# A change to a kernel

A Trainium2 kernel in raw Bass. Each change is traced through the code before it is run; then its result is given, and at the end why.

## The inputs

The reference program's inputs, by name, type and shape:

~~~text
L0_attn_x: float32 [2, 2048, 256]
L0_attn_Wq: float32 [256, 256]
L0_attn_bq: float32 [256]
L0_attn_Wk: float32 [256, 256]
L0_attn_bk: float32 [256]
L0_attn_Wv: float32 [256, 256]
L0_attn_bv: float32 [256]
L0_attn_Wo: float32 [256, 256]
L0_attn_bo: float32 [256]
L0_ffn_w1: float32 [8, 256, 128]
L0_ffn_b1: float32 [8, 128]
L0_ffn_w2: float32 [8, 128, 256]
L0_ffn_b2: float32 [8, 256]
L0_ffn_centroids: float32 [8, 256]
L0_ffn_w_route: float32 [8, 256]
L0_c: float32 [2, 256]
L0_wmod: float32 [256, 1536]
~~~

## The kernel

This version passes the check below. Parts that the changes do not touch are left out, as marked.

~~~python
import math
import concourse.bass as bass
from concourse import mybir
from contextlib import ExitStack
F32 = mybir.dt.float32
F32R = mybir.dt.float32r
ALU = mybir.AluOpType
ACT = mybir.ActivationFunctionType
AXX = mybir.AxisListType.X
P = 128
LN_EPS = 1e-5
DEN_EPS = 1e-6
NORM_EPS2 = 1e-24
GATE_MIN = 0.25
class Unit:
    def __init__(self, it, h, n_units, per_batch):
        self.it, self.h, self.n_units, self.per_batch = it, h, n_units, per_batch
    def plus(self, d):
        k = self.h + d
        return Unit(self.it + k // 2 if k // 2 else self.it, k % 2, self.n_units, self.per_batch)
    def __bool__(self):
        return not isinstance(self.it, int) or 0 <= 2 * self.it + self.h < self.n_units
    def nth(self, i):
        return isinstance(self.it, int) and 2 * self.it + self.h == i
    def count(self, n=1, c=0):
        return self.it * (2 * n) + (self.h * n + c)
    def tile(self, t):
        return self.it * 4 + (2 * self.h + t)
    def batch(self):
        return self.it // (self.per_batch // 2)
def wait(eng, sem, value):
    if isinstance(value, int) and value <= 0:
        return
    eng.wait_ge(sem, value)
MODROW_STEPS = 8
N_SMALL = 5
def adaln_block(nc, x, wqkvT, rows, cols, woT, w1, w2, b2, cT, wmod, out):
    S, E = x.shape
    B = cT.shape[1]
    NE, _, HID = w1.shape
    NC = E // P
    NT = S // P
    NU = NT // 2
    UPB = NU // B
    D = 16
    NH = E // D
    assert NC == 2 and HID == P and NE == 8 and B == 2 and UPB % 2 == 0 and NU >= 8
    NP = NE // 2
    ctx = ExitStack()
    with ctx:
        def sb(name, shape, dt=F32):
            return ctx.enter_context(nc.sbuf_tensor(name, shape, dt))
        def sem(name):
            return ctx.enter_context(nc.semaphore(name))
        def unit(u):
            return Unit(u // 2, u % 2, NU, UPB)
        def pipeline(eng, step, start, loop_from, loop_to, stop=NU):
            for u in range(start, loop_from):
                step(unit(u))
            with eng.Fori(loop_from // 2, loop_to // 2) as it:
                for h in range(2):
                    step(Unit(it, h, NU, UPB))
            for u in range(loop_to, stop):
                step(unit(u))
# ... lines 65 to 92 left out
        hid = sb("hid", [P, 2, 2, 2 * P])
        hid_g = sb("hid_g", [P, 2, 2, 2 * P])
        hid_hi = sb("hid_hi", [P, 2, 2, 2 * P], F32R)
        hid_lo = sb("hid_lo", [P, 2, 2, 2 * P], F32R)
        before = [m[:, :, :, :].rearrange("p s j n -> p (s j n)") for m in (hid, hid_g, hid_hi)]
        rows_raw, b2_raw = before[0][0:33, 0:3 * E], before[0][0:48, 3 * E:4 * E]
        bqk_raw, bo_raw = rows_raw[:, 0:2 * E], rows_raw[:, 2 * E:3 * E]
# ... lines 100 to 161 left out
        bank = [ctx.enter_context(nc.psum_tensor(f"bank{i}", [P, 512], F32)) for i in range(8)]
# ... lines 163 to 174 left out
        w_hi_done = sem("w_hi_done"); w_ready = sem("w_ready")
        small_step = sem("small_step")
        bo_ready = sem("bo_ready"); ga_bo_ready = sem("ga_bo_ready"); a_bo = sem("a_bo")
        small_ready = sem("small_ready"); bqk_step = sem("bqk_step"); bqk_ready = sem("bqk_ready")
        a_st = sem("a_st"); a_stats = sem("a_stats"); a_pow = sem("a_pow"); a_rstd = sem("a_rstd")
        a_xn = sem("a_xn"); a_tp = sem("a_tp"); a_hf = sem("a_hf"); a_hi = sem("a_hi"); a_lo = sem("a_lo")
        a_qk = sem("a_qk"); a_v = sem("a_v"); a_exp = sem("a_exp"); a_vs = sem("a_vs"); a_neg = sem("a_neg")
        a_fm = sem("a_fm"); a_ks = sem("a_ks"); a_kst = sem("a_kst"); a_kv = sem("a_kv"); a_acc = sem("a_acc")
        acc_zero = sem("acc_zero")
        f_ksum = sem("f_ksum"); f_ksrow = sem("f_ksrow"); f_step = sem("f_step"); f_kvm = sem("f_kvm")
        f_m = sem("f_m"); f_m_read = sem("f_m_read"); f_ready = sem("f_ready")
        o_prod = sem("o_prod"); o_den = sem("o_den"); o_z = sem("o_z"); o_qz = sem("o_qz"); o_tp = sem("o_tp")
        o_hi = sem("o_hi"); o_lo = sem("o_lo"); o_y = sem("o_y"); o_x1 = sem("o_x1")
        e_st = sem("e_st"); e_stats = sem("e_stats"); e_rstd = sem("e_rstd"); e_xc = sem("e_xc")
        e_h = sem("e_h"); e_sq = sem("e_sq"); e_n2 = sem("e_n2"); e_rn = sem("e_rn")
        e_tp = sem("e_tp"); e_hi = sem("e_hi"); e_lo = sem("e_lo")
        e_route = sem("e_route"); e_lgs = sem("e_lgs"); e_lgT = sem("e_lgT"); e_gstep = sem("e_gstep")
        e_shift = sem("e_shift"); e_gexp = sem("e_gexp"); e_gnat = sem("e_gnat"); e_gTp = sem("e_gTp")
        e_gT = sem("e_gT")
        e_f1 = sem("e_f1"); e_gb = sem("e_gb"); e_gelu = sem("e_gelu"); e_mul = sem("e_mul")
        e_hhi = sem("e_hhi"); e_hlo = sem("e_hlo"); e_f2 = sem("e_f2"); e_yg = sem("e_yg"); e_y = sem("e_y")
        met_v = sem("met_v"); met_g = sem("met_g"); met_t = sem("met_t")
        def wait_alone(eng, met, on, value):
            wait(eng, on, value)
            if not isinstance(value, int):
                eng.sem_inc(met, 1)
        block = ctx.enter_context(nc.Block())
        @block.sync
        def _(sp):
            def load_x(it, h):
                t = it * 4 + 2 * h
                wait(sp, x_in[h], it * 16)
                sp.dma_start(x_sb[:, bass.ds(t, 2), :], x_tiles[:, bass.ds(t, 2), :]).then_inc(x_in[h], 16)
            x_tiles = x.rearrange("(t p) e -> p t e", p=P)
            out_tiles = out.rearrange("(t p) e -> p t e", p=P)
            small = [(rows_raw[0:1, :], rows), (rows_raw[32:33, :], rows), (cols_sb[:, :], cols),
                     (b2_raw[0:2 * NE, :], b2), (b2_raw[32:32 + 2 * NE, :], b2)]
            assert len(small) == N_SMALL
            load_x(0, 0)
            sp.dma_start(wqkv_raw[:, :, :], wqkvT.rearrange("(c p) n -> p c n", p=P)).then_inc(d_qkv, 16)
            for to, of in small:
                sp.dma_start(to, of).then_inc(d_small, 16)
            load_x(0, 1)
            load_x(1, 0)
            load_x(1, 1)
            sp.dma_start(w1_raw[:, 0, :, :], w1[:, 0:P, :].rearrange("e p j -> p e j")).then_inc(d_w, 16)
            sp.dma_start(w1_raw[:, 1, :, :], w1[:, P:2 * P, :].rearrange("e p j -> p e j")).then_inc(d_w, 16)
            sp.dma_start(w2_raw, w2.rearrange("e p d -> p e d")).then_inc(d_w, 16)
            sp.dma_start(wo_sb[:, :, :], woT.rearrange("(c p) n -> p c n", p=P)).then_inc(d_wo, 16)
            with sp.Fori(2, NU // 2) as it:
                for h in range(2):
                    load_x(it, h)
            def store(u):
                wait(sp, e_y, u.count(1, 1))
                sp.dma_start(out_tiles[:, bass.ds(u.tile(0), 2), :],
                             x_sb[:, bass.ds(u.tile(0), 2), :]).then_inc(y_out[u.h], 16)
            pipeline(sp, store, 0, 2, NU - 2)
            for h in range(2):
                sp.wait_ge(y_out[h], 16 * (NU // 2))
        @block.gpsimd
        def _(pool):
# ... lines 236 to 256 left out
            def rstd_a(u):
                h = u.h
                wait(pool, a_stats, u.count(1, 1))
                wait(pool, a_xn, u.count(1, -1))
                gp.tensor_tensor(rstd[:, h, :], var_eps[:, h, :], minus_half[:, 0:2], ALU.pow).then_inc(a_pow, 1)
                wait(pool, a_pow, u.count(1, 1))
                gp.tensor_tensor(neg_mr[:, h, :], neg_mean[:, h, :], rstd[:, h, :], ALU.mult).then_inc(a_rstd, 1)
            def split_lo(u):
                h = u.h
                wait(pool, a_hi, u.count(1, 1))
                wait(pool, a_v, u.count(1, -1))
                gp.tensor_tensor(tr_lo[:, h, :, :], tr_f[:, h, :, :], tr_hi[:, h, :, :].bitcast(F32), ALU.subtract)\
                  .then_inc(a_lo, 1)
            def add_ksum(u):
                b = u.batch()
                for t in range(2):
                    wait(pool, a_fm, u.count(2, t + 1))
                    wait_alone(pool, met_g, a_kst, u.count(2, t + 1))
                    add = gp.tensor_tensor(k_sum[:, b, :], k_sum[:, b, :], k_sb[:, u.h, t, :], ALU.add)
                    add.then_inc(a_kst, 1)
            def add_bo(u):
                wait_alone(pool, met_g, a_xn, u.count(1, 1))
                xt = x_sb[:, bass.ds(u.tile(0), 2), :]
                gp.tensor_tensor(xt, xt, ga_bo[:, bass.ds(u.batch(), 1), :].to_broadcast([P, 2, E]), ALU.add)\
                  .then_inc(a_bo, 1)
            def step_a(u):
# ... lines 283 to 286 left out
                if u.plus(-1):
                    add_ksum(u.plus(-1))
                if u.nth(2):
                    pool.wait_ge(ga_bo_ready, B)
                if u.plus(-2) and not u.plus(-2).nth(NU - 4) and not u.plus(-2).nth(NU - 3):
                    add_bo(u.plus(-2))
            u0 = unit(0)
            rstd_a(u0)
            rstd_a(u0.plus(1))
            split_lo(u0)
            def make_prod(u):
                if u.nth(0):
                    pool.wait_ge(f_ksrow, 1)
                if u.nth(5):
                    pool.wait_ge(f_ksrow, B)
                wait_alone(pool, met_g, o_z, u.count(1, 0))
                gp.tensor_tensor(prod[:, :, :], q_sb[:, bass.ds(u.tile(0), 2), :],
                                 ksum_row[:, bass.ds(u.batch(), 1), :].to_broadcast([P, 2, E]),
                                 ALU.mult).then_inc(o_prod, 1)
            def make_qz(u):
                wait(pool, o_z, u.count(1, 1))
                wait_alone(pool, met_g, o_tp, u.count(1, 0))
                q4 = q_sb[:, bass.ds(u.tile(0), 2), :].rearrange("p t (h d) -> p (t h) d", d=D)
                n4 = qz[:, :, :].rearrange("p t (h d) -> p (t h) d", d=D)
                z4 = z[:, :, :].rearrange("p t (h o) -> p (t h) o", o=1).to_broadcast([P, 2 * NH, D])
                gp.tensor_tensor(n4, q4, z4, ALU.mult).then_inc(o_qz, 1)
            def rstd_e(u):
                wait(pool, e_stats, u.count(1, 1))
                wait(pool, e_h, u.count(1, -1))
                if u.nth(0):
                    pool.wait_ge(a_xn, NU)
                gp.tensor_tensor(rstd[:, u.h, :], var_eps[:, u.h, :], minus_half[:, 0:2], ALU.pow)\
                  .then_inc(e_rstd, 1)
            def norm_e(u):
                wait(pool, e_n2, u.count(1, 1))
                wait(pool, e_gnat, u.count(1, -1))
                gp.tensor_tensor(h_rn[:, u.h, :], h_n2c[:, u.h, :], minus_half[:, 0:2], ALU.pow)\
                  .then_inc(e_rn, 1)
            def lo_e(u, p):
                s = p % 2
                wait(pool, e_hhi, u.count(NP, p + 1))
                wait(pool, e_f2, u.count(NP, p - 1))
                gp.tensor_tensor(hid_lo[:, s, :, :], hid_g[:, s, :, :], hid_hi[:, s, :, :].bitcast(F32),
                                 ALU.subtract).then_inc(e_hlo, 1)
            def exp_gates(u):
                wait_alone(pool, met_g, e_shift, u.count(1, 1))
                gp.tensor_tensor(g_exp[:, :, :].rearrange("p t e -> p (t e)"), euler[:, :],
                                 shifted[:, :, :].rearrange("p t e -> p (t e)"), ALU.pow).then_inc(e_gexp, 1)
            def add_experts(u):
                wait_alone(pool, met_g, e_yg, u.count(1, 1))
                xt = x_sb[:, bass.ds(u.tile(0), 2), :]
                gp.tensor_tensor(xt, xt, y_g[:, :, :], ALU.add).then_inc(e_y, 1)
            def step_e(u):
                if u.plus(1):
                    norm_e(u.plus(1))
                if u.plus(4):
                    make_prod(u.plus(4))
                if u:
                    lo_e(u, 0)
                if u.plus(-1):
                    add_experts(u.plus(-1))
                if u:
                    lo_e(u, 1)
                if u.plus(1):
                    exp_gates(u.plus(1))
                if u:
                    lo_e(u, 2)
                if u.nth(-2) or u.nth(-1):
                    for k in range(2):
                        add_bo(unit(NU + 2 * (u.h - 2) + k))
                if u.plus(4):
                    make_qz(u.plus(4))
                if u:
                    lo_e(u, 3)
                if u.plus(3):
                    rstd_e(u.plus(3))
            pipeline(gp, step_a, 0, 2, NU - 4, NU - 2)
            make_prod(u0)
            pool.wait_ge(cent_n2_ready, 1)
            gp.tensor_tensor(cent_rn[:, :], cent_n2[:, :], minus_half[:, :], ALU.pow).then_inc(cent_ready, 1)
            step_a(unit(NU - 2))
            make_qz(u0)
            make_prod(unit(1))
            make_qz(unit(1))
            step_a(unit(NU - 1))
            rstd_e(u0)
            add_ksum(unit(NU - 1))
            step_e(unit(-2))
            step_e(unit(-1))
            pipeline(gp, step_e, 0, 2, NU - 4)
        @block.scalar
        def _(act):
# ... lines 379 to 386 left out
            def normalise(u):
                wait(act, a_rstd, u.count(1, 1))
                wait(act, a_tp, u.count(1, -1))
                for t in range(2):
                    last = ac.activation(nat[:, u.h, t, :], x_sb[:, u.tile(t), :], ACT.Identity,
                                         bias=neg_mr[:, u.h, t:t + 1], scale=rstd[:, u.h, t:t + 1])
                last.then_inc(a_xn, 1)
            def modulate(u, b):
                wait(act, a_tp, u.count(1, 1))
                wait(act, a_lo, u.count(1, -1))
                tp = bank[u.h][:, :].rearrange(chunks, c=NC)
                for c in range(NC):
                    last = ac.activation(tr_f[:, u.h, c, :], tp[:, c, :], ACT.Identity,
                                         bias=mod_col[:, c, b:b + 1] if isinstance(b, int) else mod_col[:, c, bass.ds(b, 1)],
                                         scale=mod_col[:, 2 + c, b:b + 1] if isinstance(b, int) else mod_col[:, 2 + c, bass.ds(b, 1)])
                last.then_inc(a_hf, 1)
            def negative_part(u, t):
                wait(act, a_qk, u.count(2, t + 1))
                if u.nth(0):
                    act.wait_ge(sel_ready, 1)
                ac.activation(e_sb[:, t, :], bank[2 + t][:, :], ACT.Relu, scale=-1.0).then_inc(a_neg, 1)
            def exp_qk(u, t):
                wait(act, a_neg, u.count(2, t + 1))
                ac.activation(e_sb[:, t, :], e_sb[:, t, :], ACT.Exp, scale=-1.0).then_inc(a_exp, 1)
            def keep_v(u):
                wait(act, a_v, u.count(1, 1))
                wait(act, a_kv, u.count(1, -1))
                ac.activation(v_sb[:, u.h, :, :].rearrange("p t e -> p (t e)"), bank[4 + u.h][:, :], ACT.Copy)\
                  .then_inc(a_vs, 1)
            def step_a(u):
                negative_part(u, 0)
                if u.plus(1):
                    modulate(u.plus(1), u.plus(1).batch())
                exp_qk(u, 0)
                negative_part(u, 1)
                exp_qk(u, 1)
                if u.plus(2):
                    normalise(u.plus(2))
                keep_v(u)
            u0 = unit(0)
            normalise(u0)
            act.wait_ge(modcol_ready, 1)
            modulate(u0, 0)
            normalise(u0.plus(1))
            def hi_o(u):
                wait(act, o_tp, u.count(1, 1))
                wait(act, o_y, u.count(2, 0))
                ac.activation(qz_hi[:, :, :].rearrange("p c n -> p (c n)"), bank[0][:, :], ACT.Copy).then_inc(o_hi, 1)
            def square(u):
                wait(act, e_h, u.count(1, 1))
                wait(act, e_n2, u.count(1, -1))
                for t in range(2):
                    wait(act, e_sq, u.count(2, t))
                    ac.activation(sq[:, :], nat[:, u.h, t, :], ACT.Square,
                                  accum_out=h_n2[:, u.h, t:t + 1]).then_inc(e_sq, 1)
            def hi_e(u):
                wait(act, e_tp, u.count(1, 1))
                wait(act, e_f1, u.count(NP, -NP))
                ac.activation(tr_hi[:, u.h, :, :].rearrange("p c n -> p (c n)"), bank[0][:, :], ACT.Copy)\
                  .then_inc(e_hi, 1)
            def keep_logits(u):
                wait(act, e_route, u.count(1, 1))
                ac.activation(lg_t[:, :], bank[1][0:4 * NE, 0:2 * P], ACT.Copy).then_inc(e_lgs, 1)
            def keep_gates(u):
                wait(act, e_gTp, u.count(1, 1))
                wait(act, e_gb, u.count(NP, -NP))
                ac.activation(gT[0:8 * NE, u.h, :], bank[1][0:8 * NE, 0:2 * P], ACT.Copy).then_inc(e_gT, 1)
            def gelu(u, p):
                s = p % 2
                wait(act, e_f1, u.count(NP, p + 1))
                wait(act, e_mul, u.count(NP, p - 1))
                for j in range(2):
                    e = 2 * p + j
                    last = ac.activation(hid[:, s, j, :], bank[2 + s][:, 2 * P * j:2 * P * (j + 1)], ACT.Gelu,
                                         bias=b1_sb[:, e:e + 1])
                last.then_inc(e_gelu, 1)
            def hi_hid(u, p):
                s = p % 2
                wait(act, e_mul, u.count(NP, p + 1))
                wait(act, e_f2, u.count(NP, p - 1))
                ac.activation(hid_hi[:, s, :, :].rearrange("p j n -> p (j n)"),
                              hid_g[:, s, :, :].rearrange("p j n -> p (j n)"), ACT.Copy).then_inc(e_hhi, 1)
            def step_e(u):
                n = u.plus(1)
                if u:
                    gelu(u, 0)
                if u.plus(3):
                    hi_o(u.plus(3))
                if u:
                    hi_hid(u, 0)
                if n:
                    keep_logits(n)
                if u:
                    gelu(u, 1)
                    hi_hid(u, 1)
                    gelu(u, 2)
                    hi_hid(u, 2)
                if u.plus(2):
                    square(u.plus(2))
                if u:
                    gelu(u, 3)
                if u.plus(2):
                    hi_e(u.plus(2))
                if u:
                    hi_hid(u, 3)
                if n:
                    keep_gates(n)
            pipeline(ac, step_a, 0, 2, NU - 4, NU - 1)
            hi_o(u0)
            step_a(unit(NU - 1))
            pipeline(ac, step_e, -2, 2, NU - 4)
        @block.tensor
        def _(pe):
            te = nc.tensor
            def mm3(out_ap, l_hi, l_lo, r_hi, r_lo, start, stop):
                te.matmul(out_ap, l_hi, r_hi, start=start, stop=False)
                te.matmul(out_ap, l_hi, r_lo, start=False, stop=False)
                return te.matmul(out_ap, l_lo, r_hi, start=False, stop=stop)
            def transposes(of, to):
                dst = to[:, :].rearrange(chunks, c=NC)
                for c in range(NC):
                    for t in range(2):
                        last = te.transpose(dst[:, c, t * P:(t + 1) * P], of[:, t, c * P:(c + 1) * P],
                                            ident[:, :])
                return last
            def tp_a(u):
                wait(pe, a_xn, u.count(1, 1))
                wait(pe, a_hf, u.count(1, -1))
                if u.nth(NU - 2):
                    pe.wait_ge(f_ksrow, 1)
                    pe.wait_ge(cent_n2_ready, 1)
                if u.nth(NU - 1):
                    pe.wait_ge(f_m_read, 1)
                transposes(nat[:, u.h, :, :], bank[u.h]).then_inc(a_tp, 1)
# ... lines 521 to 531 left out
            def v(u):
                h = u.h
                wait(pe, a_vs, u.count(1, -1))
                for t in range(2):
                    tok = slice(t * P, (t + 1) * P)
                    for c in range(NC):
                        last = mm3(bank[4 + h][:, t * E:(t + 1) * E], tr_hi[:, h, c, tok], tr_lo[:, h, c, tok],
                                   wqkv_hi[:, c, 2 * E:3 * E], wqkv_lo[:, c, 2 * E:3 * E], c == 0, c == NC - 1)
                last.then_inc(a_v, 1)
            def kv(u):
                h = u.h
                wait(pe, a_fm, u.count(2, 2))
                wait(pe, a_vs, u.count(1, 1))
                wait(pe, a_acc, u.count(1, -1))
                if u.nth(0):
                    pe.wait_ge(modrow_step, MODROW_STEPS * B)
                for c in range(NC):
                    f = slice(c * P, (c + 1) * P)
                    for t in range(2):
                        last = te.matmul(bank[6 + h][:, f], v_sb[:, h, t, f], k_sb[:, h, t, f],
                                         start=(t == 0), stop=(t == 1))
                last.then_inc(a_kv, 1)
            def step_a(u):
                qk(u, 0)
                if u.plus(1):
                    tp_a(u.plus(1))
                qk(u, 1)
                v(u)
                if u.plus(-1):
                    kv(u.plus(-1))
            u0 = unit(0)
            pe.wait_ge(const_ready, 1)
            tp_a(u0)
            pe.wait_ge(d_wmod[0], 16)
            pe.wait_ge(c_rep_ready, 1)
# ... lines 567 to 573 left out
            def mod_rows(b):
                wait(pe, modrow_step, MODROW_STEPS * b)
                for k in range(2):
                    pe.wait_ge(d_wmod[1 + k], 16)
                    for c in range(NC):
                        last = te.matmul(bank[6 + k][:, :], c_rep[:, c, b, :],
                                         wmod_sb[:, c, 2 * E * (k + 1):2 * E * (k + 2)],
                                         start=(c == 0), stop=(c == NC - 1))
                last.then_inc(modrow_done, 1)
            mod_rows(0)
            pe.wait_ge(qkv_ready, 1)
            pe.wait_ge(bqk_ready, 1)
            step_a(u0)
            mod_rows(1)
            pipeline(te, step_a, 1, 2, NU - 4, NU - 3)
            def sum_k(b, to):
                pe.wait_ge(a_kst, 2 * UPB * (b + 1) + 1)
                te.matmul(to, ones_f, k_sum[:, b, :], start=True, stop=True).then_inc(f_ksum, 1)
            def make_m(b, to):
                pe.wait_ge(f_kvm, b + 1)
                for c in range(NC):
                    last = te.matmul(to[:, c * E:(c + 1) * E], kv_m[:, c, :], wo_sb[:, c, :], start=True, stop=True)
                last.then_inc(f_m, 1)
# ... lines 597 to 604 left out
            pe.wait_ge(a_hf, NU - 2)
            make_m(0, bank[1])
            def tp_o(u):
                wait(pe, o_qz, u.count(1, 1))
                wait(pe, o_x1, u.count(1, 0))
                wait(pe, e_lo, u.count(1, -1))
                transposes(qz[:, :, :], bank[0]).then_inc(o_tp, 1)
            def attend(u, t):
                b = u.batch()
                wait(pe, o_lo, u.count(1, 1))
                tok = slice(t * P, (t + 1) * P)
                to = bank[0][:, t * E:(t + 1) * E]
                for c in range(NC):
                    last = mm3(to, qz_hi[:, c, tok], qz_lo[:, c, tok], m_hi[:, b, c, :], m_lo[:, b, c, :],
                               c == 0, c == NC - 1)
                last.then_inc(o_y, 1)
            def tp_e(u):
                wait(pe, e_h, u.count(1, 1))
                if u.plus(1):
                    wait(pe, o_x1, u.count(1, 2))
                transposes(nat[:, u.h, :, :], bank[0]).then_inc(e_tp, 1)
            def route(u):
                h = u.h
                wait(pe, e_lo, u.count(1, 1))
                wait(pe, e_gT, u.count(1, 0))
                for c in range(NC):
                    for k, part in enumerate((tr_hi, tr_lo)):
                        last = te.matmul(bank[1][0:4 * NE, 0:2 * P], route_r[:, c, :], part[:, h, c, :],
                                         start=(c == 0 and k == 0), stop=(c == NC - 1 and k == 1))
                last.then_inc(e_route, 1)
            def tp_logits(u):
                wait_alone(pe, met_t, e_lgs, u.count(1, 1))
                for t in range(2):
                    last = te.matmul(bank[1][:, t * 2 * NE:(t + 1) * 2 * NE], lg_t[:, t * P:(t + 1) * P],
                                     fold[:, :], start=True, stop=True)
                last.then_inc(e_lgT, 1)
            def tp_gates(u):
                wait_alone(pe, met_t, e_gnat, u.count(1, 1))
                for t in range(2):
                    last = te.transpose(bank[1][0:8 * NE, t * P:(t + 1) * P], g_hilo[:, t, :, :].rearrange("p d k -> p (d k)").bitcast(F32), ident[:, :])
                last.then_inc(e_gTp, 1)
            def first(u, p):
                h, s = u.h, p % 2
                wait(pe, e_gelu, u.count(NP, p - 1))
                for j in range(2):
                    e = 2 * p + j
                    to = bank[2 + s][:, 2 * P * j:2 * P * (j + 1)]
                    for c in range(NC):
                        last = mm3(to, w1_hi[:, c, e, :], w1_lo[:, c, e, :], tr_hi[:, h, c, :], tr_lo[:, h, c, :],
                                   c == 0, c == NC - 1)
                last.then_inc(e_f1, 1)
            def spread_gates(u, p):
                s = p % 2
                if p == 0:
                    wait(pe, e_gT, u.count(1, 1))
                wait(pe, e_mul, u.count(NP, p - 1))
                for j in range(2):
                    last = te.matmul(bank[4 + s][:, 2 * P * j:2 * P * (j + 1)], sel[:, 2 * p + j, :], gT[:, u.h, :],
                                     start=True, stop=True)
                last.then_inc(e_gb, 1)
            def second(u, p):
                s = p % 2
                wait(pe, e_hlo, u.count(NP, p + 1))
                if u.nth(0) and p == 0:
                    pe.wait_ge(f_ready, B)
                if p == 0:
                    wait(pe, e_yg, u.count(1, 0))
                for t in range(2):
                    tok = slice(t * P, (t + 1) * P)
                    to = bank[6 + t][:, 0:E]
                    if p == 0:
                        te.matmul(to, gT[:, u.h, tok], b2_r[:, :], start=True, stop=False)
                    for j in range(2):
                        e = 2 * p + j
                        last = mm3(to, hid_hi[:, s, j, tok], hid_lo[:, s, j, tok], w2_hi[:, e, :],
                                   w2_lo[:, e, :], False, p == NP - 1 and j == 1)
                last.then_inc(e_f2, 1)
            def step_e(u):
                n = u.plus(1)
                if u:
                    if not u.nth(0):
                        first(u, 0)
                    spread_gates(u, 0)
                if u.plus(3):
                    tp_o(u.plus(3))
                if n:
                    route(n)
                if u.plus(-1):
                    second(u.plus(-1), 3)
                if u:
                    first(u, 1)
                    spread_gates(u, 1)
                if n:
                    tp_logits(n)
                if u:
                    second(u, 0)
                if u.plus(3):
                    attend(u.plus(3), 0)
                if u:
                    first(u, 2)
                    spread_gates(u, 2)
                    second(u, 1)
                if u.plus(3):
                    attend(u.plus(3), 1)
                if u:
                    first(u, 3)
                    spread_gates(u, 3)
                if u.nth(-1):
                    first(n, 0)
                    make_m(1, bank[7])
                if u.plus(2):
                    tp_e(u.plus(2))
                if u:
                    second(u, 2)
                if n:
                    tp_gates(n)
            step_a(unit(NU - 2))
            qk(unit(NU - 1), 0)
            tp_o(u0)
            qk(unit(NU - 1), 1)
            pe.wait_ge(f_ready, 1)
            attend(u0, 0)
            attend(u0, 1)
            v(unit(NU - 1))
            kv(unit(NU - 2))
            kv(unit(NU - 1))
            step_e(unit(-2))
            sum_k(1, bank[5][:, 0:E])
            pe.wait_ge(w_ready, NU)
            step_e(unit(-1))
            pipeline(te, step_e, 0, 2, NU - 4)
            second(unit(NU - 1), 3)
        @block.vector
        def _(dve):
            ve = nc.vector
            TT = ve.tensor_tensor
            for rows in (bqk_r[:, :], b2_r[:, :], gT[:, :, :], g_hilo[:, :, :, :]):
                last = ve.memset(rows.bitcast(F32), 0.0)
            last.then_inc(zero_rows, 1)
            ve.memset(ones_r[:, :].bitcast(F32), 1.0).then_inc(ones_ready, 1)
            ve.memset(kv_acc[:, :, :, :], 0.0).then_inc(acc_zero, 1)
            def stats_of(u, x_ready, st, done, pooled):
                h = u.h
                x_ready()
                for t in range(2):
                    last = ve.bn_stats(stats[:, h, t, :], x_sb[:, u.tile(t), :])
                last.then_inc(st, 1)
                wait(dve, pooled, u.count(1, -1))
                wait_alone(dve, met_v, st, u.count(2, 1))
# ... lines 754 to 759 left out
            def stats_a(u):
                stats_of(u, lambda: dve.wait_ge(x_in[u.h], (u.it + 1) * 16), a_st, a_stats, a_rstd)
            u0 = unit(0)
            stats_a(u0)
            dve.wait_ge(c_exp_ready, 1)
            ve.tensor_scalar(c_den[:, :, :], c_exp[:, :, :], 1.0, None, ALU.add).then_inc(silu_step, 1)
            dve.wait_ge(silu_step, 1)
            ve.reciprocal(c_rec[:, :, :], c_den[:, :, :]).then_inc(silu_step, 1)
            dve.wait_ge(silu_step, 2)
            TT(c_silu[:, :, :], c_sb[:, :, :], c_rec[:, :, :], ALU.mult).then_inc(silu_step, 1)
            dve.wait_ge(silu_step, 3)
            for c in range(NC):
# ... lines 772 to 777 left out
            for c in range(NC):
                dve.wait_ge(qkv_step, c + 1)
                last = TT(wqkv_lo[:, c, :], wqkv_raw[:, c, :], wqkv_hi[:, c, :].bitcast(F32), ALU.subtract)
            last.then_inc(qkv_ready, 1)
            dve.wait_ge(d_small, 16 * N_SMALL)
# ... lines 783 to 785 left out
            dve.wait_ge(bqk_step, 1)
            TT(bqk_r[32:33, :], bqk_raw[32:33, :], bqk_t[32:33, :].bitcast(F32), ALU.subtract).then_inc(bqk_ready, 1)
            n = 2 * NE
            ve.tensor_copy(route_r[:, :, 0:n], route_raw)
            ve.tensor_copy(b2_r[0:n, :], b2_raw[0:n, :])
            ve.tensor_copy(b2_t[32:32 + n, :], b2_raw[32:32 + n, :]).then_inc(small_step, 1)
            dve.wait_ge(small_step, 1)
            TT(route_r[:, :, n:2 * n], route_raw, route_r[:, :, 0:n].bitcast(F32), ALU.subtract)
            TT(b2_r[32:32 + n, :], b2_raw[32:32 + n, :], b2_t[32:32 + n, :].bitcast(F32), ALU.subtract)
            TT(cent_sq[:, :, :], route_raw[:, :, 0:NE], route_raw[:, :, 0:NE], ALU.mult)
            dve.wait_ge(const_ready, 1)
            TT(fold[:, :], ident[0:2 * n, 0:n], ident[0:2 * n, n:2 * n], ALU.add).then_inc(small_ready, 1)
            dve.wait_ge(modcol_done, 1)
            mc = bank[5][:, 0:4 * B].rearrange("p (k b) -> p k b", b=B)
            ve.tensor_copy(mod_col[:, 0:2, :], mc[:, 0:2, :])
            ve.tensor_scalar(mod_col[:, 2:4, :], mc[:, 2:4, :], 1.0, None, ALU.add).then_inc(modcol_ready, 1)
            ve.tensor_copy(bo_sb, bank[5][:, E:2 * E]).then_inc(bo_ready, 1)
            stats_a(u0.plus(1))
            def mod_rows(b):
                dve.wait_ge(modrow_done, b + 1)
# ... lines 806 to 823 left out
                dve.wait_ge(modrow_step, MODROW_STEPS * (b + 1))
                TT(ga_bo[:, b, :], bo_sb, mod_row[:, b, 0, :], ALU.mult).then_inc(ga_bo_ready, 1)
            def split_a(u):
                h = u.h
                wait(dve, a_hf, u.count(1, 1))
                wait(dve, a_v, u.count(1, -1))
                ve.tensor_copy(tr_hi[:, h, :, :], tr_f[:, h, :, :]).then_inc(a_hi, 1)
            def feature_map(u, t):
                h = u.h
                wait(dve, a_exp, u.count(2, t + 1))
                if t == 0:
                    wait(dve, a_kv, u.count(1, -1))
                    wait(dve, a_kst, u.count(2, -1))
                ve.scalar_tensor_tensor(q_sb[:, u.tile(t), :], bank[2 + t][:, 0:E], 1.0, e_sb[:, t, 0:E],
                                        ALU.add, ALU.max)
                ve.scalar_tensor_tensor(k_sb[:, h, t, :], bank[2 + t][:, E:2 * E], 1.0, e_sb[:, t, E:2 * E],
                                        ALU.add, ALU.max).then_inc(a_fm, 1)
            def add_kv(u):
                b = u.batch()
                wait(dve, a_kv, u.count(1, 1))
                wait(dve, a_acc, u.count(1, 0))
                acc = kv_acc[:, b, :, :].rearrange("p c n -> p (c n)")
                TT(acc, acc, bank[6 + u.h][:, 0:E], ALU.add).then_inc(a_acc, 1)
            def split_weights(u):
                i = u.count(1, 0)
                if isinstance(i, int):
                    dve.wait_ge(d_w, 48)
                src = w_raw[:, bass.ds(i, 1), :]
                hi = w_hi[:, bass.ds(i, 1), :]
                ve.tensor_copy(hi, src).then_inc(w_hi_done, 1)
                wait(dve, w_hi_done, u.count(1, 1))
                TT(w_lo[:, bass.ds(i, 1), :], src, hi.bitcast(F32), ALU.subtract).then_inc(w_ready, 1)
            def step_a(u):
                if u.plus(-2):
                    add_kv(u.plus(-2))
                split_weights(u)
                if u.plus(1):
                    split_a(u.plus(1))
                feature_map(u, 0)
                feature_map(u, 1)
                if u.plus(3):
                    stats_a(u.plus(3))
            dve.wait_ge(const_ready, 1)
            ve.tensor_copy(sel[:, :, :], sel_f[:, :, :]).then_inc(sel_ready, 1)
            split_a(u0)
            stats_a(unit(2))
            mod_rows(0)
            dve.wait_ge(acc_zero, 1)
            step_a(u0)
            mod_rows(1)
            pipeline(ve, step_a, 1, 2, NU - 4, NU - 3)
            def mask_kv(b, sums):
                dve.wait_ge(f_ksum, b + 1)
                ve.tensor_copy(ksum_row[:, b, :], sums).then_inc(f_ksrow, 1)
                dve.wait_ge(f_ksrow, b + 1)
                dve.wait_ge(a_acc, UPB * (b + 1))
                wait(dve, f_m, b)
                for c in range(NC):
                    last = ve.scalar_tensor_tensor(kv_b[:, c, :], ksum_row[:, b, c * P:(c + 1) * P],
                                                   bv_sb[:, c:c + 1], kv_acc[:, b, c, :], ALU.mult, ALU.add)
                last.then_inc(f_step, 1)
                dve.wait_ge(f_step, 2 * b + 1)
                for c in range(NC):
                    last = TT(kv_m[:, c, :], kv_b[:, c, :], head_mask[:, :], ALU.mult)
                last.then_inc(f_kvm, 1)
            def split_m(b, product):
                dve.wait_ge(f_m, b + 1)
                for c in range(NC):
                    last = TT(m_f[:, c, :], product[:, c * E:(c + 1) * E], mod_row[:, b, 0, :], ALU.mult)
                last.then_inc(f_m_read, 1)
                dve.wait_ge(f_m_read, b + 1)
                ve.tensor_copy(m_hi[:, b, :, :], m_f[:, :, :]).then_inc(f_step, 1)
                dve.wait_ge(f_step, 2 * b + 2)
                TT(m_lo[:, b, :, :], m_f[:, :, :], m_hi[:, b, :, :].bitcast(F32), ALU.subtract)\
                    .then_inc(f_ready, 1)
            def denominators(u):
                wait(dve, o_prod, u.count(1, 1))
                wait(dve, o_qz, u.count(1, 0))
                ve.tensor_reduce(den[:, :, :].rearrange("p t h -> p (t h)"),
                                 prod[:, :, :].rearrange("p t (h d) -> p (t h) d", d=D),
                                 axis=AXX, op=ALU.add).then_inc(o_den, 1)
                wait(dve, o_den, u.count(2, 1))
                ve.tensor_scalar(den_e[:, :, :], den[:, :, :], DEN_EPS, None, ALU.add).then_inc(o_den, 1)
                wait(dve, o_den, u.count(2, 2))
                ve.reciprocal(z[:, :, :], den_e[:, :, :]).then_inc(o_z, 1)
            def lo_o(u):
                wait(dve, o_hi, u.count(1, 1))
                TT(qz_lo[:, :, :].rearrange("p c n -> p (c n)"), bank[0][:, :],
                   qz_hi[:, :, :].rearrange("p c n -> p (c n)").bitcast(F32), ALU.subtract).then_inc(o_lo, 1)
            def add_attention(u):
                wait(dve, o_y, u.count(2, 2))
                if u.nth(0):
                    dve.wait_ge(a_bo, NU - 4)
                if u.nth(NU - 4):
                    dve.wait_ge(a_bo, NU)
                xt = x_sb[:, bass.ds(u.tile(0), 2), :]
                TT(xt, xt, bank[0][:, :].rearrange("p (t e) -> p t e", t=2), ALU.add).then_inc(o_x1, 1)
            def stats_e(u):
                def x_ready():
                    if u.nth(0):
                        dve.wait_ge(a_rstd, NU)
                    wait_alone(dve, met_v, o_x1, u.count(1, 1))
                stats_of(u, x_ready, e_st, e_stats, e_rstd)
            def modulate_e(u):
                h, b = u.h, u.batch()
                if u.nth(0):
                    dve.wait_ge(a_kv, NU - 1)
                    dve.wait_ge(a_kst, 2 * NU - 1)
                wait(dve, e_rstd, u.count(1, 1))
                wait(dve, e_tp, u.count(1, -1))
                wait(dve, e_sq, u.count(2, -2))
                for t in range(2):
                    ve.scalar_tensor_tensor(xc[:, t, :], x_sb[:, u.tile(t), :], mv[:, h, t, 0:1],
                                            mod_row[:, b, 2, :], ALU.subtract, ALU.mult).then_inc(e_xc, 1)
                for t in range(2):
                    wait(dve, e_xc, u.count(2, t + 1))
                    last = ve.scalar_tensor_tensor(nat[:, h, t, :], xc[:, t, :], rstd[:, h, t:t + 1],
                                                   mod_row[:, b, 1, :], ALU.mult, ALU.add)
                last.then_inc(e_h, 1)
            def clip_norm(u):
                wait(dve, e_sq, u.count(2, 2))
                wait(dve, e_rn, u.count(1, -1))
                ve.tensor_scalar(h_n2c[:, u.h, :], h_n2[:, u.h, :], NORM_EPS2, None, ALU.max).then_inc(e_n2, 1)
            def lo_e(u):
                h = u.h
                wait(dve, e_hi, u.count(1, 1))
                TT(tr_lo[:, h, :, :].rearrange("p c n -> p (c n)"), bank[0][:, :],
                   tr_hi[:, h, :, :].rearrange("p c n -> p (c n)").bitcast(F32), ALU.subtract).then_inc(e_lo, 1)
            def gate(u, p):
                s = p % 2
                wait(dve, e_gelu, u.count(NP, p + 1))
                wait(dve, e_gb, u.count(NP, p + 1))
                wait(dve, e_hlo, u.count(NP, p - 1))
                TT(hid_g[:, s, :, :].rearrange("p j n -> p (j n)"), hid[:, s, :, :].rearrange("p j n -> p (j n)"),
                   bank[4 + s][:, :], ALU.mult).then_inc(e_mul, 1)
            G = 8
            def gates_a(u):
                wait(dve, e_lgT, u.count(1, 1))
                wait(dve, e_rn, u.count(1, 1))
                lg = bank[1][:, 0:4 * NE].rearrange("p (t k) -> p t k", t=2)
                TT(cosw[:, :, :], lg[:, :, 0:NE],
                   cent_rn[:, :].rearrange("p (o e) -> p o e", o=1).to_broadcast([P, 2, NE]), ALU.mult)\
                    .then_inc(e_gstep, 1)
                wait(dve, e_gstep, u.count(G, 1))
                for t in range(2):
                    last = ve.scalar_tensor_tensor(logit[:, t, :], cosw[:, t, :], h_rn[:, u.h, t:t + 1],
                                                   lg[:, t, NE:2 * NE], ALU.mult, ALU.add)
                last.then_inc(e_gstep, 1)
                wait_alone(dve, met_v, e_gstep, u.count(G, 2))
                for t in range(2):
                    last = ve.max(top[:, t, :], logit[:, t, :])
                last.then_inc(e_gstep, 1)
                wait(dve, e_gstep, u.count(G, 3))
                TT(shifted[:, :, :], logit[:, :, :], top[:, :, 0:1].to_broadcast([P, 2, NE]), ALU.subtract)\
                    .then_inc(e_shift, 1)
                TT(chosen[:, :, :], logit[:, :, :], top[:, :, 1:2].to_broadcast([P, 2, NE]), ALU.is_ge)\
                    .then_inc(e_gstep, 1)
            def gates_b(u):
                wait(dve, e_gstep, u.count(G, 4))
                wait(dve, e_gexp, u.count(1, 1))
                TT(g_sel[:, :, :], g_exp[:, :, :], chosen[:, :, :], ALU.mult).then_inc(e_gstep, 1)
                wait(dve, e_gstep, u.count(G, 5))
                ve.tensor_reduce(g_sum[:, :], g_sel[:, :, :], axis=AXX, op=ALU.add).then_inc(e_gstep, 1)
                wait(dve, e_gstep, u.count(G, 6))
                ve.reciprocal(g_rec[:, :], g_sum[:, :]).then_inc(e_gstep, 1)
                wait(dve, e_gstep, u.count(G, 7))
                wait(dve, e_gTp, u.count(1, 0))
                rec = g_rec[:, :].rearrange("p (t o) -> p t o", o=1).to_broadcast([P, 2, NE])
                rec2 = g_rec[:, :].rearrange("p (t d o) -> p t d o", d=1, o=1).to_broadcast([P, 2, 2, NE])
                two = [m[:, :, :].rearrange("p t (d e) -> p t d e", d=1).to_broadcast([P, 2, 2, NE]) for m in (g_sel, g_f)]
                TT(g_f[:, :, :], g_sel[:, :, :], rec, ALU.mult)
                TT(g_hilo[:, :, :, 0:NE], two[0], rec2, ALU.mult).then_inc(e_gstep, 1)
                wait(dve, e_gstep, u.count(G, 8))
                TT(g_hilo[:, :, :, NE:2 * NE].bitcast(F32), two[1], g_hilo[:, :, :, 0:NE].bitcast(F32), ALU.subtract)\
                    .then_inc(e_gnat, 1)
            def scale_experts(u):
                b = u.batch()
                wait(dve, e_f2, u.count(NP, NP))
                wait(dve, e_y, u.count(1, 0))
                for t in range(2):
                    last = TT(y_g[:, t, :], bank[6 + t][:, 0:E], mod_row[:, b, 3, :], ALU.mult)
                last.then_inc(e_yg, 1)
            def step_e(u):
                n = u.plus(1)
                if n:
                    clip_norm(n)
                if u:
                    gate(u, 0)
                if u.plus(3):
                    lo_o(u.plus(3))
                if u.plus(-1):
                    scale_experts(u.plus(-1))
                if u and u.plus(4):
                    denominators(u.plus(4))
                if u:
                    gate(u, 1)
                if u.nth(-1):
                    mask_kv(1, bank[5][:, 0:E])
                if n:
                    gates_a(n)
                if u.plus(2):
                    modulate_e(u.plus(2))
                if u.nth(-2):
                    denominators(u.plus(4))
                if u:
                    gate(u, 2)
                if u.plus(3):
                    add_attention(u.plus(3))
                if n:
                    gates_b(n)
                if u:
                    gate(u, 3)
                if u.plus(2):
                    lo_e(u.plus(2))
                if u.nth(-1):
                    denominators(u.plus(4))
                if u.plus(3):
                    stats_e(u.plus(3))
            mask_kv(0, bank[0][:, 0:E])
            dve.wait_ge(cent_done, 1)
            ve.tensor_scalar(cent_n2[:, :], bank[0][:, E:E + NE], NORM_EPS2, None, ALU.max).then_inc(cent_n2_ready, 1)
            step_a(unit(NU - 3))
            split_m(0, bank[1])
            step_a(unit(NU - 2))
            denominators(u0)
            lo_o(u0)
            denominators(unit(1))
            add_kv(unit(NU - 3))
            split_weights(unit(NU - 1))
            dve.wait_ge(w_ready, NU)
            feature_map(unit(NU - 1), 0)
            add_attention(u0)
            feature_map(unit(NU - 1), 1)
            stats_e(u0)
            add_kv(unit(NU - 2))
            add_kv(unit(NU - 1))
            step_e(unit(-2))
            dve.wait_ge(cent_ready, 1)
            step_e(unit(-1))
            split_m(1, bank[7])
            pipeline(ve, step_e, 0, 2, NU - 4)
            scale_experts(unit(NU - 1))
            dve.wait_ge(e_yg, NU)
            xt = x_sb[:, NT - 2:NT, :]
            TT(xt, xt, y_g[:, :, :], ALU.add).then_inc(e_y, 1)
def kernel(**inputs):
    import numpy as np
    import concourse.bacc as bacc
    from concourse.bass_utils import run_bass_kernel_spmd
    a = {k.replace("L0_", ""): np.asarray(v) for k, v in inputs.items()}
    B, S, E = a["attn_x"].shape
    route = np.concatenate([a["ffn_centroids"].T, a["ffn_w_route"].T], axis=1)
    given = {
        "x": a["attn_x"].reshape(B * S, E),
        "wqkvT": np.concatenate([a["attn_Wq"].T, a["attn_Wk"].T, a["attn_Wv"].T], axis=1),
        "rows": np.concatenate([a["attn_bq"], a["attn_bk"], a["attn_bo"]]).reshape(1, 3 * E),
        "cols": np.concatenate([route[:P], route[P:], a["attn_bv"].reshape(2, P).T, a["ffn_b1"].T], axis=1),
        "woT": a["attn_Wo"].T,
        "w1": a["ffn_w1"],
        "w2": a["ffn_w2"],
# ... lines 1084 to 1089 left out
    for name, value in given.items():
        value = np.ascontiguousarray(value)
        arrays[f"in_{name}"] = value
        args.append(nc.dram_tensor(f"in_{name}", value.shape, mybir.dt.from_np(value.dtype), kind="ExternalInput").ap())
    out = nc.dram_tensor("out_0", (B * S, E), F32, kind="ExternalOutput").ap()
    adaln_block(nc, *args, out)
    got = run_bass_kernel_spmd(nc, [arrays], core_ids=[0])
    return got.results[0]["out_0"].reshape(B, S, E)
~~~

## The check

Each version is built for the chip and then run in the instruction-level simulator with its race detector on. The run must end, and the outputs must be finite and agree with the reference within bounds. A version can fail by a data race, a semaphore race, a deadlock, NaN or inf, wrong values, a read of memory that it has not written, or a refusal by the build. The simulator fills memory that was never written with NaN and refuses most reads of bytes that still belong to an earlier tile.

## Change 1, to the kernel above

~~~diff
--- before.py
+++ after.py
@@ -192,12 +192,18 @@
         e_shift = sem("e_shift"); e_gexp = sem("e_gexp"); e_gnat = sem("e_gnat"); e_gTp = sem("e_gTp")
         e_gT = sem("e_gT")
         e_f1 = sem("e_f1"); e_gb = sem("e_gb"); e_gelu = sem("e_gelu"); e_mul = sem("e_mul")
-        e_hhi = sem("e_hhi"); e_hlo = sem("e_hlo"); e_f2 = sem("e_f2"); e_yg = sem("e_yg"); e_y = sem("e_y")
+        e_hhi = sem("e_hhi"); e_hlo = sem("e_hlo"); e_hlo_v = sem("e_hlo_v"); e_f2 = sem("e_f2"); e_yg = sem("e_yg"); e_y = sem("e_y")
         met_v = sem("met_v"); met_g = sem("met_g"); met_t = sem("met_t")
         def wait_alone(eng, met, on, value):
             wait(eng, on, value)
             if not isinstance(value, int):
                 eng.sem_inc(met, 1)
+        def lo_made(u, p):
+            if p < 0:
+                u, p = u.plus(-1), p + NP
+            if u.nth(NU - 1) or u.nth(NU - 2):
+                return e_hlo_v, u.count(NP, p + 1) - NP * (NU - 2)
+            return e_hlo, u.count(NP, p + 1)
         block = ctx.enter_context(nc.Block())
         @block.sync
         def _(sp):
@@ -323,6 +329,8 @@
                 gp.tensor_tensor(h_rn[:, u.h, :], h_n2c[:, u.h, :], minus_half[:, 0:2], ALU.pow)\
                   .then_inc(e_rn, 1)
             def lo_e(u, p):
+                if u.nth(NU - 1) or u.nth(NU - 2):
+                    return
                 s = p % 2
                 wait(pool, e_hhi, u.count(NP, p + 1))
                 wait(pool, e_f2, u.count(NP, p - 1))
@@ -351,11 +359,11 @@
                     exp_gates(u.plus(1))
                 if u:
                     lo_e(u, 2)
+                if u.plus(4):
+                    make_qz(u.plus(4))
                 if u.nth(-2) or u.nth(-1):
                     for k in range(2):
                         add_bo(unit(NU + 2 * (u.h - 2) + k))
-                if u.plus(4):
-                    make_qz(u.plus(4))
                 if u:
                     lo_e(u, 3)
                 if u.plus(3):
@@ -470,12 +478,14 @@
                 n = u.plus(1)
                 if u:
                     gelu(u, 0)
+                if u.nth(-1):
+                    keep_logits(n)
                 if u.plus(3):
                     hi_o(u.plus(3))
                 if u:
                     hi_hid(u, 0)
-                if n:
-                    keep_logits(n)
+                    if n:
+                        keep_logits(n)
                 if u:
                     gelu(u, 1)
                     hi_hid(u, 1)
@@ -664,7 +674,7 @@
                 last.then_inc(e_gb, 1)
             def second(u, p):
                 s = p % 2
-                wait(pe, e_hlo, u.count(NP, p + 1))
+                wait(pe, *lo_made(u, p))
                 if u.nth(0) and p == 0:
                     pe.wait_ge(f_ready, B)
                 if p == 0:
@@ -685,10 +695,14 @@
                     if not u.nth(0):
                         first(u, 0)
                     spread_gates(u, 0)
-                if u.plus(3):
+                if u.nth(-1):
+                    route(n)
                     tp_o(u.plus(3))
-                if n:
-                    route(n)
+                else:
+                    if u.plus(3):
+                        tp_o(u.plus(3))
+                    if n:
+                        route(n)
                 if u.plus(-1):
                     second(u.plus(-1), 3)
                 if u:
@@ -710,8 +724,8 @@
                     first(u, 3)
                     spread_gates(u, 3)
                 if u.nth(-1):
+                    make_m(1, bank[7])
                     first(n, 0)
-                    make_m(1, bank[7])
                 if u.plus(2):
                     tp_e(u.plus(2))
                 if u:
@@ -725,11 +739,14 @@
             pe.wait_ge(f_ready, 1)
             attend(u0, 0)
             attend(u0, 1)
+            kv(unit(NU - 2))
+            tp_o(unit(1))
             v(unit(NU - 1))
-            kv(unit(NU - 2))
+            attend(unit(1), 0)
+            attend(unit(1), 1)
             kv(unit(NU - 1))
-            step_e(unit(-2))
             sum_k(1, bank[5][:, 0:E])
+            tp_e(u0)
             pe.wait_ge(w_ready, NU)
             step_e(unit(-1))
             pipeline(te, step_e, 0, 2, NU - 4)
@@ -953,9 +970,15 @@
                 s = p % 2
                 wait(dve, e_gelu, u.count(NP, p + 1))
                 wait(dve, e_gb, u.count(NP, p + 1))
-                wait(dve, e_hlo, u.count(NP, p - 1))
+                wait(dve, *lo_made(u, p - 2))
                 TT(hid_g[:, s, :, :].rearrange("p j n -> p (j n)"), hid[:, s, :, :].rearrange("p j n -> p (j n)"),
                    bank[4 + s][:, :], ALU.mult).then_inc(e_mul, 1)
+            def lo_hid(u, p):
+                s = p % 2
+                wait(dve, e_hhi, u.count(NP, p + 1))
+                wait(dve, e_f2, u.count(NP, p - 1))
+                TT(hid_lo[:, s, :, :], hid_g[:, s, :, :], hid_hi[:, s, :, :].bitcast(F32), ALU.subtract)\
+                    .then_inc(e_hlo_v, 1)
             G = 8
             def gates_a(u):
                 wait(dve, e_lgT, u.count(1, 1))
@@ -1009,6 +1032,8 @@
                     clip_norm(n)
                 if u:
                     gate(u, 0)
+                if u.nth(NU - 1) or u.nth(NU - 2):
+                    lo_hid(u, 0)
                 if u.plus(3):
                     lo_o(u.plus(3))
                 if u.plus(-1):
@@ -1017,26 +1042,32 @@
                     denominators(u.plus(4))
                 if u:
                     gate(u, 1)
+                if u.nth(NU - 1) or u.nth(NU - 2):
+                    lo_hid(u, 1)
                 if u.nth(-1):
                     mask_kv(1, bank[5][:, 0:E])
                 if n:
                     gates_a(n)
                 if u.plus(2):
                     modulate_e(u.plus(2))
-                if u.nth(-2):
-                    denominators(u.plus(4))
                 if u:
                     gate(u, 2)
+                if u.nth(NU - 1) or u.nth(NU - 2):
+                    lo_hid(u, 2)
                 if u.plus(3):
                     add_attention(u.plus(3))
+                if u.nth(-1):
+                    denominators(u.plus(4))
                 if n:
                     gates_b(n)
+                if u.nth(-1):
+                    split_m(1, bank[7])
                 if u:
                     gate(u, 3)
+                if u.nth(NU - 1) or u.nth(NU - 2):
+                    lo_hid(u, 3)
                 if u.plus(2):
                     lo_e(u.plus(2))
-                if u.nth(-1):
-                    denominators(u.plus(4))
                 if u.plus(3):
                     stats_e(u.plus(3))
             mask_kv(0, bank[0][:, 0:E])
@@ -1055,12 +1086,16 @@
             add_attention(u0)
             feature_map(unit(NU - 1), 1)
             stats_e(u0)
+            lo_o(unit(1))
             add_kv(unit(NU - 2))
+            modulate_e(u0)
+            add_attention(unit(1))
+            denominators(unit(2))
             add_kv(unit(NU - 1))
-            step_e(unit(-2))
+            lo_e(u0)
+            stats_e(unit(1))
             dve.wait_ge(cent_ready, 1)
             step_e(unit(-1))
-            split_m(1, bank[7])
             pipeline(ve, step_e, 0, 2, NU - 4)
             scale_experts(unit(NU - 1))
             dve.wait_ge(e_yg, NU)
~~~

### Trace

1. Hunks in order.
   - New semaphore `e_hlo_v` and helper `lo_made`, which picks `e_hlo` or `e_hlo_v`.
   - Pool `lo_e` returns early for units NU-2 and NU-1. Pool `step_e` puts `make_qz(u.plus(4))` before the `add_bo` pair.
   - Scalar `step_e`: `keep_logits(0)` comes before `hi_o(2)` at unit -1; otherwise its place is kept under `if u`.
   - Tensor: `second` waits by `lo_made`. At unit -1, `route(0)` (bank 1) precedes `tp_o(2)` (bank 0), and `make_m(1)` (bank 7) precedes `first(0,0)` (bank 2). `step_e(-2)` is unrolled among `v`, `kv` and `sum_k`.
   - Vector: `gate` waits by `lo_made`, and new `lo_hid` writes `hid_lo`. `denominators(3)` and `split_m(1)` move inside `step_e(-1)`, and `step_e(-2)` is unrolled.

2. Is every call of the old `step_e(-2)` still made once? On tensor it held `tp_o(1)`, `attend(1,0)`, `attend(1,1)` and `tp_e(0)`; all four appear. On vector it held `lo_o(1)`, `modulate_e(0)`, `denominators(2)`, `add_attention(1)`, `lo_e(0)` and `stats_e(1)`; all six appear. Pool and scalar still call it. In `step_e(-1)`, `denominators(3)` and `split_m(1)` occur once each. No call is lost or doubled.

3. Tensor prologue, waits. `kv(NU-2)` needs a_fm 2NU-2, a_vs NU-1 and a_acc NU-3; scalar runs `keep_v(NU-2)` before `hi_o(0)`, and vector has passed `add_kv(NU-4)`. `tp_o(1)` needs o_qz 2 and o_x1 1. Pool's `make_qz(1)` precedes its `step_a(NU-1)`, and `add_attention(0)` needs only scalar's first exp of NU-1. `v(NU-1)` needs a_vs NU-2, so scalar finishes `keep_v(NU-1)` and reaches `hi_o(1)`. `lo_o(1)` follows and frees `attend(1,0)`. The chain runs forward.

4. Vector then does `add_kv(NU-2)` and `modulate_e(0)`. The latter waits a_kv NU-1, a_kst 2NU-1 and e_rstd 1. The first is met by `kv(NU-2)`, the second by pool's `add_ksum(NU-2)`, the third by `rstd_e(0)` after `stats_e(0)`. `add_attention(1)` needs o_y 4, from attends that precede `kv(NU-1)`. `denominators(2)` needs o_prod 3: `make_prod(2)` waits o_z 2, already given. `add_kv(NU-1)` needs a_kv NU; `kv(NU-1)` waits a_vs NU and a_acc NU-2, both met. `sum_k(1)` needs a_kst 2NU+1, given by pool before its `step_e(-2)`. `tp_e(0)` needs e_h 1 and o_x1 2, both met.

5. Bank 0: could `tp_e(0)` overwrite the attention result? `wait(pe, o_x1, u.count(1, 2))` is 2, so `add_attention(1)` has read it. `tp_o(2)` waits e_lo 1, after `lo_e(0)` read bank 0; `hi_e(0)` is behind that through e_hi. Bank 5: `sum_k(1)` follows `kv(NU-1)`, whose a_vs NU means `keep_v(NU-1)` has read it.

6. `modulate_e(0)` now runs before a_kv reaches NU. Can it, or `square(0)` behind e_h, hit bytes that `kv(NU-1)` still reads? The printed waits cover NU-2, which is slot 0 of `k_sb` and `v_sb`. Slot 1 would be exposed only if `xc`, `nat`, `sq` or `h_n2` lay there. Their declarations are in the left-out lines. The older guard did not wait for pool's add of NU-1 either, which speaks against `k_sb` slot 1. For `v_sb` slot 1 the printed code does not decide, and this remains a residual doubt.

7. Tensor `step_e(-1)`: `route(0)` (e_lo 1), `tp_o(2)` (o_qz 3), `tp_logits(0)`, attends of 2, `make_m(1)`, `first(0,0)`, `tp_e(1)`, `tp_gates(0)`. Pool `make_qz(2)` waits o_z 3 and o_tp 2, both given before. Vector: `clip_norm(0)`, `lo_o(2)`, `mask_kv(1)`, `gates_a(0)`, `modulate_e(1)`, `add_attention(2)`, `denominators(3)`, `gates_b(0)`, `split_m(1)`, `lo_e(1)`, `stats_e(2)`. Scalar `keep_logits(0)` needs only e_route 1, so placing it first is satisfiable. `denominators(3)` needs o_prod 4; pool's order is `norm_e(0)`, `make_prod(3)` with o_z 3, `exp_gates(0)`. e_gexp 1 follows e_shift 1 from the earlier `gates_a(0)`.

8. Does `split_m(1)` inside the step block anything? f_m 2 comes from `make_m(1)`, which waits f_kvm 2 from the earlier `mask_kv(1)` and stands after attends that vector has already served. `tp_e(1)` waits e_h 2 and o_x1 3, both earlier on vector, so `lo_e(1)` is fed. Bank 7 was read by `add_kv(NU-1)` before f_kvm 2, and `second(0,0)` waits `f_ready, B`. `spread_gates(0,1)` on bank 5 is still behind `make_m(1)`, hence behind the `ksum_row` copy. f_step runs 1, 2, 3, 4 as its waits demand.

9. Pool reorder: `make_qz(3)` needs o_z 4 and o_tp 3, and neither depends on the `add_bo` of NU-2 and NU-1. No cycle.

10. `lo_made` arithmetic. Symbolic unit, h=0, p=0: argument -2 gives unit it-1, h=1, p=2, count (it-1)*8+4+3 = 8it-1; the old value was 8it-1. p=1: (it-1)*8+8 = 8it, equal. Unit 0, p=0: -1; p=1: 0; both are skipped. Unit NU-2, p=0: e_hlo 4(NU-2)-1, pool's `lo_e(NU-3,2)`. p=2: e_hlo_v 1. Unit NU-1, p=0: the previous unit is NU-2, value 3; p=3: 6. `second(NU-1,3)` waits 8, and `lo_hid` increments exactly 8 times.

11. `hid_lo` hand-over from pool to vector. `lo_hid(NU-2,0)` waits e_f2 4(NU-2)-1, so `second(NU-3,2)` has read slot 0, after pool's write behind e_hlo. `gate(NU-2,0)` also waited for that pool read of `hid_g`. `hi_hid` overwrites `hid_hi` only after e_f2, and `second` waited for e_hlo_v. The scalar read of `hid_g` is behind e_hhi. All three operands lie in SBUF, with dtypes and views like pool's old ones, so they are legal on vector.

12. Tail deadlock, u=NU-2. `lo_hid(u,0)` needs `hi_hid(u,0)`: scalar has no `hi_o` there, and e_f2 4u-1 is done. `lo_hid(u,1)` needs `hi_hid(u,1)` with e_f2 4u, from `second(u-1,3)`, issued before `first(u,1)`. Scalar's `keep_logits(NU-1)` before it needs `route(NU-1)`, whose e_lo NU came one step earlier. `lo_hid(u,2)` needs e_f2 4u+1 from `second(u,0)`, which waits e_hlo_v 1 and `e_yg` NU-2; `scale_experts(NU-3)` stands between `lo_hid(u,0)` and `gate(u,1)`. `lo_hid(u,3)` needs e_f2 4u+2 from `second(u,1)`, before `first(u,3)`. u=NU-1 repeats this on e_hlo_v 5 to 8.

13. Adjacent same-engine hazards on vector: `lo_hid` follows `gate` and reads `hid_g`. Its e_hhi wait comes from scalar, which waited e_mul, so the write is complete. The Trainium skill's page on VectorE perf modes warns that consecutive vector operations without a semaphore can read stale data; here a semaphore path exists.

14. Weighing: no printed wait fails and no cycle was found. The riskiest new access is vector's `hid_lo` write in the last two units, closed by `wait(dve, e_f2, u.count(NP, p - 1))`. What remains is an unseen alias met by the earlier `modulate_e(0)` and `square(0)`, which would show as a data race. The forecast is that the version passes.

Verdict before the run: it passes the check (chance of passing: 84 in 100).

### Result

The version passed the check.

## Why change 1 passed

A near version failed with a semaphore race:

~~~text
SemaphoreRace: DVE (I-4413) increments semaphore 199:e_hlo from 56 to 57 and is not ordered after PE (I-2905)'s wait for it >= 56, which can be met by Pool (I-666) (incremented it to 56) and also by this update: on hardware the wait may pass after either.
~~~

From that version to this one:

~~~diff
--- before.py
+++ after.py
@@ -193,5 +193,5 @@
         e_gT = sem("e_gT")
         e_f1 = sem("e_f1"); e_gb = sem("e_gb"); e_gelu = sem("e_gelu"); e_mul = sem("e_mul")
-        e_hhi = sem("e_hhi"); e_hlo = sem("e_hlo"); e_f2 = sem("e_f2"); e_yg = sem("e_yg"); e_y = sem("e_y")
+        e_hhi = sem("e_hhi"); e_hlo = sem("e_hlo"); e_hlo_v = sem("e_hlo_v"); e_f2 = sem("e_f2"); e_yg = sem("e_yg"); e_y = sem("e_y")
         met_v = sem("met_v"); met_g = sem("met_g"); met_t = sem("met_t")
         def wait_alone(eng, met, on, value):
@@ -199,4 +199,10 @@
             if not isinstance(value, int):
                 eng.sem_inc(met, 1)
+        def lo_made(u, p):
+            if p < 0:
+                u, p = u.plus(-1), p + NP
+            if u.nth(NU - 1) or u.nth(NU - 2):
+                return e_hlo_v, u.count(NP, p + 1) - NP * (NU - 2)
+            return e_hlo, u.count(NP, p + 1)
         block = ctx.enter_context(nc.Block())
         @block.sync
@@ -669,5 +675,5 @@
             def second(u, p):
                 s = p % 2
-                wait(pe, e_hlo, u.count(NP, p + 1))
+                wait(pe, *lo_made(u, p))
                 if u.nth(0) and p == 0:
                     pe.wait_ge(f_ready, B)
@@ -965,5 +971,5 @@
                 wait(dve, e_gelu, u.count(NP, p + 1))
                 wait(dve, e_gb, u.count(NP, p + 1))
-                wait(dve, e_hlo, u.count(NP, p - 1))
+                wait(dve, *lo_made(u, p - 2))
                 TT(hid_g[:, s, :, :].rearrange("p j n -> p (j n)"), hid[:, s, :, :].rearrange("p j n -> p (j n)"),
                    bank[4 + s][:, :], ALU.mult).then_inc(e_mul, 1)
@@ -973,5 +979,5 @@
                 wait(dve, e_f2, u.count(NP, p - 1))
                 TT(hid_lo[:, s, :, :], hid_g[:, s, :, :], hid_hi[:, s, :, :].bitcast(F32), ALU.subtract)\
-                    .then_inc(e_hlo, 1)
+                    .then_inc(e_hlo_v, 1)
             G = 8
             def gates_a(u):
~~~

The easiest place to break was the change of producer for `hid_lo`: Pool makes it up to unit NU-3, and Vector's `lo_hid` makes the last two units. The message's 56 equals `NP * (NU - 2)` with NP = 4, so NU = 16. Tensor's `second(unit(13), 3)` waits for 56, which Pool's `lo_e(unit(13), 3)` should supply.

In the near version `lo_hid(unit(14), 0)` raised the same `e_hlo`. Its guards order it neither after that wait nor after Pool's increment to 56: `e_f2` reaches 55 with `second(unit(13), 2)`, and the preceding `gate` asks `e_hlo` only for 55. Vector's update could therefore stand in for Pool's missing one. Tensor would then likely read slot 1 of `hid_lo` too early; that outcome was not run.

Here `.then_inc(e_hlo_v, 1)` gives Vector its own counter, and `lo_made` sends each consumer to the right one: unit 13 to `e_hlo` 56, unit 14 p = 0 to `e_hlo_v` 1, unit 15 p = 3 to `e_hlo_v` 8. The deciding rule is that an increment that a wait did not count, and that could stand in for one that it counted, must be ordered after that wait or after the increments that the wait counted.

The trace in hindsight. The forecast was right. Steps 10 and 11 carried it: the remapped counts are correct, including 3 for `gate` of unit NU-1 at p = 0 and 8 for the last `second`, and the slot hand-over through `e_f2` holds. The gap is that no step asked whether increments from Pool and Vector could meet one wait, which is the very reason for `e_hlo_v`; step 14 named the slot overwrite as the main risk instead. Step 6 rested on left-out declarations. The pass shows that the checker reported no conflict from the earlier `modulate_e(0)` or `square(0)`; it does not show the layout or settle the chip.

To carry over. When part of a buffer's production moves to another engine, check whether the new producer's increment is ordered, for every wait on the old counter that did not count it, after that wait or after the increments that the wait counted; if not, check that a separate semaphore is used and that every consumer's threshold is remapped across the boundary.
